# A change to a kernel

A Trainium2 kernel in Tile for eight cores. Each change is traced through the code before it is run; then its result is given, and at the end why.

## The inputs

From the reference program:

~~~python
kernel_name = 'mk_adaln_d1_jaxref_r8_443441'
~~~

The reference program's inputs, by name, type and shape, before any split over the cores:

~~~text
L0_attn_hidden_states: bfloat16 [8, 512, 128]
L0_attn_Wq: bfloat16 [128, 1024]
L0_attn_Wk: bfloat16 [128, 1024]
L0_attn_Wv: bfloat16 [128, 1024]
L0_attn_Wo: bfloat16 [1024, 128]
L0_attn_rel_bias: bfloat16 [32, 16]
L0_ffn_Wg: bfloat16 [8, 128]
L0_ffn_W1: bfloat16 [8, 352, 128]
L0_ffn_W2: bfloat16 [8, 352, 128]
L0_ffn_W3: bfloat16 [8, 128, 352]
L0_c: bfloat16 [8, 128]
L0_wmod: bfloat16 [128, 768]
~~~

## The kernel

This version passes the check below.

~~~python
import ml_dtypes
import numpy as np
from concourse import mybir
import concourse.bass as bass
F = mybir.dt.float32
FR = mybir.dt.float32r
BF = mybir.dt.bfloat16
U32 = mybir.dt.uint32
A = mybir.AluOpType
AF = mybir.ActivationFunctionType
AX = mybir.AxisListType
S, D, H, DK, E, HID = 512, 128, 16, 64, 8, 352
NB, MAXD = 32, 128
SHIFT = 20.0
NEARW = 474
H0 = (0, 128, 224)
GL = 601
RL = 1023
def input_shard_spec():
    ax = ("core_a", "core_b", "hbm")
    return {"L0_attn_hidden_states": (ax, None, None), "L0_c": (ax, None)}
def _bucket(rp):
    rp = np.asarray(rp)
    nb = NB // 2
    ret = (rp > 0).astype(np.int32) * nb
    a = np.abs(rp)
    me = nb // 2
    f = np.maximum(a, 1).astype(np.float32)
    large = me + (np.log(f / np.float32(me)) / np.float32(np.log(MAXD / me)) * np.float32(nb - me)).astype(np.int32)
    large = np.minimum(large, nb - 1)
    return ret + np.where(a < me, a, large)
def _consts():
    n = np.arange(GL)
    oh = np.zeros((NB, GL), np.float32)
    oh[_bucket(383 - n), n] += 1.0
    oh[15] -= 1.0
    dl = np.zeros((NB, 128), np.float32)
    dl[31] += 1.0
    dl[15] -= 1.0
    rel = np.concatenate([oh, dl], 1)
    sel = np.zeros((E, E, 128), np.float32)
    for e in range(E):
        sel[e, e] = 1.0
    return rel, sel.reshape(E, E * 128), np.eye(128, dtype=np.float32)
EBW = {
    0: {0: (0, 218), 1: (0, 256), 2: (0, 256), 3: None},
    1: {0: None, 1: (0, 90), 2: (0, 218), 3: (0, 256)},
}
def kernel(tc, ins, outs):
    nc = tc.nc
    rel_np, sel_np, eye_np = _consts()
    rel_d = nc.inline_tensor(rel_np.astype(ml_dtypes.bfloat16), name="c_rel")
    eye_d = nc.inline_tensor(eye_np, name="c_eye")
    rel2 = np.zeros((NB, RL), np.float32)
    rel2[_bucket(S - 1 - np.arange(RL)), np.arange(RL)] = 1.0
    rel2_d = nc.inline_tensor(rel2, name="c_rel2")
    bex = nc.dram_tensor("bias_rows", [8, 2, 128, RL - 127], F)
    rscr = nc.dram_tensor("r_scratch", [H, RL], F)
    gscr = nc.dram_tensor("g_scratch", [H, GL], F)
    x_in, c_in = ins["L0_attn_hidden_states"], ins["L0_c"]
    PE, ACT, DVE, POOL = (
        mybir.EngineType.PE,
        mybir.EngineType.Activation,
        mybir.EngineType.DVE,
        mybir.EngineType.Pool,
    )
    with tc.sbuf_pool(name="sb", bufs=1) as sb, tc.sbuf_pool(name="wk", bufs=1) as wk, tc.sbuf_pool(
        name="nz", bufs=2
    ) as nz, tc.sbuf_pool(name="fw", bufs=3) as fw, tc.psum_pool(
        name="ps", bufs=1
    ) as ps, tc.sbuf_pool(name="ebp", bufs=3) as ebp, tc.sbuf_pool(name="pp", bufs=5) as pp:
        SP = mybir.EngineType.SP
        EVERY = {PE, ACT, DVE, POOL, SP}
        pro = tc.manual_schedule(engines=EVERY)
        pro.__enter__()
        c_b = sb.tile([128, 1], BF, name="c_b")
        nc.scalar.dma_start(c_b[:], c_in[0:1, :].rearrange("o d -> d o"))
        x_b = sb.tile([128, 4, 128], BF, name="x_b")
        nc.sync.dma_start(x_b[:].rearrange("p (h c) d -> p h c d", h=2), x_in[0].rearrange("(h p c) d -> p h c d", h=2, c=2))
        wmod_b = sb.tile([128, 768], BF, name="wmod_b")
        nc.scalar.dma_start(wmod_b[:], ins["L0_wmod"][:, :])
        nc.scalar.preload_act_table_set("natural_log_exp_and_others")
        eye = sb.tile([128, 128], F, name="eye")
        nc.sync.dma_start(eye[:], eye_d[:, :])
        relc = sb.tile([NB, GL + 128], BF, name="relc")
        nc.gpsimd.dma_start(relc[:], rel_d[:, :])
        rb_b = sb.tile([NB, H], BF, name="rb_b")
        nc.gpsimd.dma_start(rb_b[:], ins["L0_attn_rel_bias"][:, :])
        wq = sb.tile([128, 1024], BF, name="wq")
        nc.sync.dma_start(wq[:], ins["L0_attn_Wq"][:, :])
        wkk = sb.tile([128, 1024], BF, name="wkk")
        nc.sync.dma_start(wkk[:], ins["L0_attn_Wk"][:, :])
        wv = sb.tile([128, 1024], FR, name="wv")
        warm = sb.tile([128, S], BF, name="warm")
        nc.vector.memset(warm[:], 0.0)
        shiftc = sb.tile([128, 1], F, name="shiftc")
        nc.vector.memset(shiftc[:], -SHIFT)
        epsc = sb.tile([128, 1], F, name="epsc")
        nc.vector.memset(epsc[:], 1e-5)
        nhalf = sb.tile([128, 2], F, name="nhalf")
        nc.vector.memset(nhalf[:], -0.5)
        addc = sb.tile([128, 4], F, name="addc")
        nc.vector.memset(addc[:, 0:4:2], 0.0)
        nc.vector.memset(addc[:, 1:4:2], 1.0)
        vt = sb.tile([128, 4, 8, 3, 64], FR, name="vt")
        nc.gpsimd.memset(vt[:, :, :, 1, :].bitcast(F), 1.0)
        iot = sb.tile([128, 2, E], F, name="iot")
        modv = sb.tile([128, 4], F, name="modv")
        gB = sb.tile([128, 128], F, name="gB")
        gB0 = sb.tile([128, 128], F, name="gB0")
        clow = sb.tile([128, H], F, name="clow")
        ot = sb.tile([128, 8, S], FR, name="ot")
        x2 = sb.tile([128, 4, 128], F, name="x2")
        def gtile(shape, name, dt=F):
            return ps.tile(shape, dt, name=name, tag="g", bufs=3)
        def htile(h, shape, name):
            return ps.tile(shape, F, name=name, tag="m") if h else gtile(shape, name)
        wps = ps.tile([128, S], F, name="wps", tag="m")
        def warmup(n):
            for _ in range(n):
                nc.tensor.matmul(wps[:], warm[:, 0:128], warm[:], start=True, stop=True)
        def filler(n, t=None):
            t = t or ps.tile([128, S], F, name="fil", tag="m")
            for _ in range(n):
                nc.tensor.matmul(t[:], warm[:, 0:128], warm[:], start=True, stop=True)
        ec = wk.tile([128, 2], F, name="ec")
        nc.scalar.activation(ec[:, 0:1], c_b[:], AF.Exp, scale=-1.0)
        nc.vector.tensor_scalar(ec[:, 1:2], ec[:, 0:1], 1.0, None, op0=A.add)
        nc.vector.reciprocal(ec[:, 1:2], ec[:, 1:2])
        sc = wk.tile([128, 1], F, name="sc")
        nc.gpsimd.tensor_tensor(sc[:], c_b[:], ec[:, 1:2], op=A.mult)
        scp = wk.tile([128, 2], BF, name="scp")
        nc.gpsimd.tensor_copy(scp[:, 0:1], sc[:])
        nc.gpsimd.tensor_tensor(scp[:, 1:2], sc[:], scp[:, 0:1], op=A.subtract)
        nc.gpsimd.dma_start(wv[:, 0:512], ins["L0_attn_Wv"][:, 0:512])
        st = wk.tile([128, 4, 6], F, name="st")
        mv = wk.tile([128, 4, 2], F, name="mv")
        rs = wk.tile([128, 4], F, name="rs")
        rstd = wk.tile([128, 4], F, name="rstd")
        for h in range(2):
            cs = slice(2 * h, 2 * h + 2)
            for c in (2 * h, 2 * h + 1):
                nc.vector.bn_stats(st[:, c, :], x_b[:, c, :])
            for c in (2 * h, 2 * h + 1):
                nc.vector.bn_aggr(mv[:, c, :], st[:, c, :])
            nc.scalar.activation(rs[:, cs], mv[:, cs, 1], AF.Ln, bias=epsc[:, 0:1])
            nc.scalar.activation(rstd[:, cs], rs[:, cs], AF.Exp, scale=-0.5)
        xh = wk.tile([128, 4, 128], F, name="xh", tag="xh")
        mp = gtile([128, 512], "mp")
        def mod_vectors():
            warmup(9)
            for n, i in enumerate((0, 1, 3, 4)):
                for k in range(2):
                    nc.tensor.matmul(
                        mp[:, n : n + 1], wmod_b[:, i * 128 : (i + 1) * 128], scp[:, k : k + 1], start=(k == 0), stop=(k == 1)
                    )
            warmup(2)
            nc.vector.tensor_tensor(modv[:], mp[:, 0:4], addc[:], op=A.add)
        for c in range(4):
            if c == 2:
                mod_vectors()
            nc.vector.tensor_scalar(
                xh[:, c, :], x_b[:, c, :], mv[:, c, 0:1], rstd[:, c : c + 1], op0=A.subtract, op1=A.mult
            )
        rb = wk.tile([NB, H], F, name="rb")
        gsb = wk.tile([H, GL], F, name="gsb")
        halves = ((0, 301), (301, GL))
        h32 = wk.tile([128, S], F, name="h32", tag="h32")
        hh = sb.tile([128, S], BF, name="hh")
        hl = sb.tile([128, S], BF, name="hl")
        hhr = sb.tile([128, S], BF, name="hhr")
        hlr = sb.tile([128, S], BF, name="hlr")
        hr = sb.tile([128, S], FR, name="hr")
        gps = [gtile([H, 301], "gps"), None]
        for h in range(2):
            hT = gtile([128, 256], "hT")
            for c in range(2):
                nc.tensor.transpose(hT[:, c * 128 : c * 128 + 128], xh[:, 2 * h + c, :], eye[:])
            lo, hi = halves[h]
            if h:
                gps[1] = gtile([H, 301], "gps")
            nc.tensor.matmul(gps[h][:, 0 : hi - lo], rb_b[:], relc[:, lo:hi], start=True, stop=True)
            cols = slice(h * 256, h * 256 + 256)
            nc.scalar.activation(
                h32[:, cols].rearrange("d (p c) -> d c p", c=2),
                hT[:].rearrange("d (c p) -> d c p", c=2),
                AF.Identity,
                bias=modv[:, 0:1],
                scale=modv[:, 1:2],
            )
            nc.vector.tensor_copy(hh[:, cols], h32[:, cols])
            nc.vector.tensor_tensor(hl[:, cols], h32[:, cols], hh[:, cols], op=A.subtract)
        warmup(3)
        for h, (lo, hi) in enumerate(halves):
            nc.scalar.activation(gsb[:, lo:hi], gps[h][:, 0 : hi - lo], AF.Exp)
        nc.sync.dma_start(gscr[:, :], gsb[:])
        nc.gpsimd.tensor_copy(hhr[:], hh[:, ::-1])
        nc.vector.tensor_copy(hlr[:], hl[:, ::-1])
        nc.gpsimd.tensor_copy(hr[:], h32[:, ::-1])
        nc.gpsimd.dma_start(wv[:, 512:1024], ins["L0_attn_Wv"][:, 512:1024])
        nc.vector.tensor_copy(rb[:], rb_b[:])
        for e in range(E):
            nc.gpsimd.memset(iot[:, :, e], float(e))
        vtc = sb.tile([128, 2, 8, 2, 64], FR, name="vtc")
        def low_table():
            mp2 = htile(1, [128, H], "mp2")
            nc.tensor.matmul(mp2[:], relc[:, GL : GL + 128], rb_b[:], start=True, stop=True)
            nc.scalar.activation(clow[:], mp2[:], AF.Exp)
            for a in range(2):
                nc.gpsimd.tensor_copy(
                    vtc[:, a, :, 1 - a, :],
                    clow[:].rearrange("p (i a) -> p a i", a=2)[:, a, :].unsqueeze(2).to_broadcast([128, 8, 64]),
                )
        gaT = sb.tile([128, 1], F, name="gaT")
        scB = wk.tile([128, 2, 128], BF, name="scB", tag="scB")
        def gate_rows():
            for k in range(2):
                nc.gpsimd.tensor_copy(scB[:, k, :], scp[:, k : k + 1].to_broadcast([128, 128]))
        def gate_vectors():
            mp3 = gtile([128, 129], "mp3")
            for k in range(2):
                nc.tensor.matmul(
                    mp3[:, 0:128], scB[:, k, :], wmod_b[:, 5 * 128 : 6 * 128], start=(k == 0), stop=(k == 1), skip_group_check=True
                )
            for k in range(2):
                nc.tensor.matmul(
                    mp3[:, 128:129], wmod_b[:, 2 * 128 : 3 * 128], scp[:, k : k + 1], start=False, stop=(k == 1), skip_group_check=True
                )
            sg2 = wk.tile([128, 129], F, name="sg2")
            nc.vector.tensor_scalar(sg2[:], mp3[:], 0.0, 2.0, op0=A.is_ge, op1=A.mult)
            gn_ = wk.tile([128, 129], F, name="gn_")
            nc.vector.tensor_scalar(gn_[:], mp3[:], -1.0, 0.25, op0=A.mult, op1=A.max)
            nc.vector.tensor_tensor(gn_[:], gn_[:], mp3[:], op=A.max)
            nc.vector.scalar_tensor_tensor(gB[:], sg2[:, 0:128], -1.0, gn_[:, 0:128], op0=A.add, op1=A.mult)
            nc.vector.scalar_tensor_tensor(gaT[:], sg2[:, 128:129], -1.0, gn_[:, 128:129], op0=A.add, op1=A.mult)
        def load_eb(i):
            t = ebp.tile([128, 2, NEARW], F, name="eb")
            g0 = gscr[2 * i : 2 * i + 2, :]
            nc.sync.dma_start(t[:], bass.AP(tensor=g0.tensor, offset=g0.offset, ap=[[1, 128], [GL, 2], [1, NEARW]]))
            return t
        wg_b = sb.tile([E, 128], BF, name="wg_b")
        w3t = sb.tile([128, 3, E, 128], BF, name="w3t")
        w1t = sb.tile([128, E * HID], BF, name="w1t")
        w2t = sb.tile([128, E * HID], BF, name="w2t")
        wo_r = sb.tile([128, 8, 128], FR, name="wo_r")
        wgf = wk.tile([E, 128], F, name="wgf")
        sel8 = wk.tile([8, 4, 2, 64], FR, name="sel8", tag="h32")
        zr = wk.tile([8, 2, 64], F, name="zr")
        def late_loads(n):
            if n == 2:
                nc.sync.dma_start(wg_b[:], ins["L0_ffn_Wg"][:, :])
            if n == 4:
                for u, h0 in enumerate(H0):
                    nc.sync.dma_start_transpose(
                        w3t[:, u, :, :].rearrange("p e d -> p (e d)"),
                        ins["L0_ffn_W3"].rearrange("e d h -> (e d) h")[:, h0 : h0 + 128],
                    )
            if n == 1:
                nc.sync.dma_start_transpose(w1t[:, 0 : E * HID], ins["L0_ffn_W1"].rearrange("e h d -> (e h) d"))
            if n == 3:
                nc.sync.dma_start_transpose(w2t[:, 0 : E * HID], ins["L0_ffn_W2"].rearrange("e h d -> (e h) d"))
        def late_prep(n):
            if n == 2:
                gate_rows()
            if n == 3:
                nc.gpsimd.dma_start(wo_r[:], ins["L0_attn_Wo"].rearrange("(c p) d -> p c d", p=128))
                nc.gpsimd.tensor_copy(wgf[:], wg_b[:])
                nc.gpsimd.memset(onec[:], 1.0)
            if n == 8:
                nc.gpsimd.tensor_copy(gB0[:], gB[:])
                nc.gpsimd.memset(gB0[0 : H0[1] + 128 - H0[2], :], 0.0)
            if n == 12:
                for a in range(2):
                    nc.gpsimd.tensor_copy(
                        sel8[:, :, a, :], eye[0:8, a * 4 : a * 4 + 4].unsqueeze(2).to_broadcast([8, 4, 64])
                    )
        qk_hi = sb.tile([128, 8, 2, S], BF, name="qk_hi")
        qk_lo = sb.tile([128, 8, 2, S], BF, name="qk_lo")
        NQ = S // 2
        def proj_qk(i):
            for m, (w, hs_) in enumerate(((wq, (hh, hl)), (wkk, (hhr, hlr)))):
                pj = gtile([128, S], "prj") if i else psa.tile([128, S], F, name="prj0", tag="sp", bufs=2)
                for n in range(2):
                    nc.tensor.matmul(pj[:], w[:, i * 128 : (i + 1) * 128], hs_[n][:], start=(n == 0), stop=(n == 1))
                nc.scalar.copy(qk_hi[:, i, m, :], pj[:])
                nc.vector.tensor_tensor(qk_lo[:, i, m, :], pj[:], qk_hi[:, i, m, :], op=A.subtract)
        def proj_v(j, half):
            pj = htile(j == 3 and half == 0, [128, S], "prv")
            rev = slice((3 - j) * 128, (4 - j) * 128)
            nc.tensor.matmul(pj[:], hr[:, rev], wv[:, half * 512 : (half + 1) * 512], start=True, stop=True)
            srcv = pj[:].rearrange("p (h u d) -> p h u d", u=2, d=64)
            dst = vt[:, j, half * 4 : half * 4 + 4, 0:3:2, :]
            if j % 2:
                nc.vector.tensor_copy(dst, srcv)
            else:
                nc.scalar.copy(dst, srcv)
            if j == 3:
                hs_ = slice(half * 4, half * 4 + 4)
                for a in range(2):
                    nc.gpsimd.tensor_tensor(
                        vtc[:, a, hs_, a, :],
                        vt[:, 3, hs_, 2 * a, :].bitcast(F),
                        clow[:].rearrange("p (i a) -> p a i", a=2)[:, a, hs_].unsqueeze(2).to_broadcast([128, 4, 64]),
                        op=A.mult,
                    )
        Ps, pvt, ozt = {}, {}, {}
        later = []
        JU = {0: ((0, 1), (2, 3)), 1: ((1, 2), (3, 0))}
        def scores(s, u):
            h, i = s
            q0 = h * NQ
            sp = psa.tile([128, 2, 2, NQ], F, name="sp", tag="sp", bufs=2)
            P = pp.tile([128, 2, 2, NQ], FR, name="P")
            for g, j in enumerate(JU[h][u]):
                for n, (kk, qq) in enumerate(((qk_hi, qk_hi), (qk_lo, qk_hi), (qk_hi, qk_lo))):
                    for a in range(2):
                        r = slice(a * 64, a * 64 + 64)
                        nc.tensor.matmul(
                            sp[:, a, g, :],
                            kk[r, i, 1, (3 - j) * 128 : (4 - j) * 128],
                            qq[r, i, 0, q0 : q0 + NQ],
                            start=(n == 0 and g == 0),
                            stop=(n == 2),
                            skip_group_check=True,
                        )
            nc.scalar.activation(P[:], sp[:], AF.Exp, bias=shiftc[:, 0:1], scale=0.25)
            for g, j in enumerate(JU[h][u]):
                if EBW[h][j]:
                    w = EBW[h][j][1]
                    m0 = q0 - 128 * j + 256
                    args = (P[:, :, g, 0:w], P[:, :, g, 0:w].bitcast(F), ebs[s][:, :, m0 : m0 + w])
                    if (h, j) in ((0, 1), (1, 3)) or (s, j) == ((1, 7), 2):
                        later.append((u, args))
                    else:
                        nc.gpsimd.tensor_tensor(*args, op=A.mult)
            Ps[s, u] = P
        def late_mults(us=(0, 1)):
            for u, args in later:
                if u in us:
                    nc.vector.tensor_tensor(*args, op=A.mult)
            later[:] = [x for x in later if x[0] not in us]
        def pv(s):
            h, i = s
            t = gtile([128, 2, NQ], "pv") if slot_no(s) % 2 and slot_no(s) >= 5 else ps.tile([128, 2, NQ], F, name="pv", tag="m")
            for u in range(2):
                P = Ps.pop((s, u))
                for g, j in enumerate(JU[h][u]):
                    for a in range(2):
                        nc.tensor.matmul(
                            t[:, a, :],
                            (vtc[:, a, i, :, :] if (h, j) == (0, 3) else vt[:, j, i, a : a + 2, :]).rearrange("p u d -> p (u d)"),
                            P[:, a, g, :],
                            start=(u == 0 and g == 0 and a == 0),
                            stop=(u == 1 and g == 1),
                            skip_group_check=True,
                        )
            pvt[s] = t
        def slot_no(s):
            return s[0] * 8 + s[1]
        def evac(s):
            t = pvt.pop(s)
            k = slot_no(s)
            if k % 2 == 0:
                ozt[k // 2] = nz.tile([128, 2, 2, NQ], F, name="oz", bufs=2)
            oz = ozt[k // 2]
            if k == 15:
                nc.scalar.copy(oz[:, k % 2], t[:])
            else:
                nc.vector.tensor_copy(oz[:, k % 2], t[:])
            for dst in ("zr", "zc") if k >= 14 else ("zc",):
                for a in range(2):
                    z = 64 - a * 64
                    row = oz[z : z + 1, k % 2, a, :].rearrange("o (x y) -> o x y", x=4)
                    if dst == "zr":
                        nc.sync.dma_start(zr[a * 4 : a * 4 + 4, k - 14, :], row)
                    else:
                        nc.sync.dma_start(zc[k * 8 + a * 4 : k * 8 + a * 4 + 4, :], row)
        zris = []
        def recip(k):
            if not zris:
                zris.append(wk.tile([8, 2, 64], FR, name="zri", tag="scB"))
            zri = zris[0]
            with nc.allow_low_precision(reason="fp32r matmul operand"):
                nc.vector.reciprocal(zri[:, k - 14, :], zr[:, k - 14, :])
        def spread(k):
            rz = ps.tile([128, 4, NQ // 4], F, name="rz", tag="m")
            for x in range(4):
                nc.tensor.matmul(
                    rz[:, x, :],
                    sel8[:, x, :, :].rearrange("p a d -> p (a d)"),
                    zris[0][:, k - 14, :],
                    start=(x == 0),
                    stop=True,
                    skip_group_check=True,
                )
            inv = rz[:].rearrange("p x y -> p (x y)")
            if k == 15:
                norm_scale(k, inv)
            else:
                rs14 = nz.tile([128, 2, NQ], F, name="lnz", bufs=2)
                nc.scalar.copy(rs14[:, 0, :], inv)
                norm_scale(k, rs14[:, 0, :], nc.gpsimd)
        def norm_scale(k, rz, eng=None):
            h, i = SL[k]
            oz = ozt[k // 2]
            for a in range(2):
                r = slice(a * 64, a * 64 + 64)
                (eng or nc.vector).tensor_tensor(
                    ot[r, i, h * NQ : (h + 1) * NQ].rearrange("k (c p) -> k p c", c=2),
                    oz[r, k % 2, a, :].rearrange("k (p c) -> k p c", c=2),
                    rz[r, :].rearrange("k (p c) -> k p c", c=2),
                    op=A.mult,
                )
        lnzs = {}
        def norm_ln(k):
            oz = ozt[k // 2]
            lnz = nz.tile([128, 2, NQ], F, name="lnz", bufs=2)
            for a in range(2):
                o, z = a * 64, 64 - a * 64
                nc.scalar.activation(lnz[o : o + 64, :, :], oz[z : z + 64, :, a, :], AF.Ln)
            lnzs[k] = lnz
        def norm_exp(k):
            nc.scalar.activation(lnzs[k][:], lnzs[k][:], AF.Exp, scale=-1.0)
        def norm_pair_scale(k):
            for j in range(2):
                norm_scale(k + j, lnzs[k][:, j, :])
        zc = sb.tile([128, NQ // 4], F, name="zc")
        okz = sb.tile([128, 1], F, name="okz")
        okb = sb.tile([H, 1], F, name="okb")
        onec = sb.tile([128, 1], F, name="onec")
        flag = sb.tile([1, 1], mybir.dt.int32, name="flag")
        def in_range(ok, src, lo, hi, shape, name, tag):
            g1 = wk.tile(shape, F, name=name, tag=tag)
            nc.vector.tensor_scalar(g1[:], src[:], lo, None, op0=A.is_ge)
            nc.vector.scalar_tensor_tensor(g1[:], src[:], hi, g1[:], op0=A.is_le, op1=A.mult)
            nc.vector.tensor_reduce(ok[:], g1[:], axis=AX.X, op=A.min)
        def bias_check():
            in_range(okb, gsb, float(np.exp(-30.0)), float(np.exp(30.0)), [H, GL], "gbs", "xh")
        def z_check():
            in_range(okz, zc, 2.0**-60, 2.0**60, [128, NQ // 4], "gzs", "gzs")
        def z_count():
            t = htile(1, [1, 1], "cnt")
            nc.tensor.matmul(t[:], okz[:], onec[:], start=True, stop=False)
            nc.tensor.matmul(t[:], okb[:], onec[0:H, :], start=False, stop=True)
            nc.vector.tensor_scalar(flag[:], t[:], 128.0 + H - 0.5, None, op0=A.is_lt)
        aos = {}
        def wo_part(h, lo, hi):
            if lo == 0:
                aos[h] = gtile([128, NQ], "ao")
            ao = aos[h]
            for i in range(lo, hi):
                nc.tensor.matmul(ao[:], wo_r[:, i, :], ot[:, i, h * NQ : (h + 1) * NQ], start=(i == 0), stop=(i == 7))
        def wo_done(h):
            ao = aos[h]
            aoT = nz.tile([128, NQ], F, name="tmp", tag="tmp")
            if h:
                nc.scalar.activation(aoT[:], ao[:], AF.Identity, scale=gaT[:, 0:1])
            else:
                nc.vector.tensor_scalar(aoT[:], ao[:], gaT[:, 0:1], None, op0=A.mult)
            aos[h] = aoT
        def wo_mm(h):
            wo_part(h, 0, 8)
            wo_done(h)
        h2f = sb.tile([128, S], F, name="h2f")
        h2b = sb.tile([128, S], BF, name="h2b")
        wgT = wk.tile([128, E], F, name="wgT")
        def wg_prep():
            t = gtile([128, E], "wgp")
            nc.tensor.transpose(t[:], wgf[:], eye[0:E, 0:E])
            nc.vector.tensor_copy(wgT[:], t[:])
        xh2s, lns = {}, {}
        wts = sb.tile([128, 4, E], F, name="wts")
        def ln2_a(h):
            aoT = aos.pop(h)
            cs = slice(2 * h, 2 * h + 2)
            at = htile(h, [128, 2, 128], "at")
            for c in range(2):
                nc.tensor.transpose(at[:, c, :], aoT[:, c * 128 : (c + 1) * 128], eye[:])
            nc.vector.tensor_tensor(x2[:, cs, :], at[:], x_b[:, cs, :], op=A.add)
            st = nz.tile([128, 2, 6], F, name="st2")
            for c in range(2):
                nc.vector.bn_stats(st[:, c, :], x2[:, 2 * h + c, :])
            lns[h] = st
        def ln2_s(h):
            st = lns[h]
            mv = nz.tile([128, 2, 2], F, name="mv2")
            for c in range(2):
                nc.vector.bn_aggr(mv[:, c, :], st[:, c, :])
            rs = nz.tile([128, 2], F, name="rs2")
            nc.vector.tensor_scalar(rs[:], mv[:, :, 1], 1e-5, None, op0=A.add)
            rstd = nz.tile([128, 2], F, name="rstd2")
            lns[h] = (mv, rs, rstd)
        def ln2_r(h, act=False):
            mv, rs, rstd = lns[h]
            if act:
                nc.scalar.activation(rs[:], rs[:], AF.Ln)
                nc.scalar.activation(rstd[:], rs[:], AF.Exp, scale=-0.5)
            else:
                nc.gpsimd.tensor_tensor(rstd[:], rs[:], nhalf[:], op=A.pow)
        def ln2_x(h):
            mv, rs, rstd = lns.pop(h)
            xh2 = nz.tile([128, 2, 128], F, name="xh2", bufs=1)
            for c in range(2):
                nc.vector.tensor_scalar(
                    xh2[:, c, :], x2[:, 2 * h + c, :], mv[:, c, 0:1], rstd[:, c : c + 1], op0=A.subtract, op1=A.mult
                )
            xh2s[h] = xh2
        def ln2_b(h):
            xh2 = xh2s.pop(h)
            t = htile(h, [128, NQ], "hT2")
            for c in range(2):
                nc.tensor.transpose(t[:, c * 128 : (c + 1) * 128], xh2[:, c, :], eye[:])
            hs_ = slice(h * NQ, (h + 1) * NQ)
            if h:
                for dst in (h2b, h2f):
                    nc.scalar.activation(dst[:, hs_], t[:], AF.Identity, bias=modv[:, 2:3], scale=modv[:, 3:4])
            else:
                nc.vector.tensor_scalar(h2f[:, hs_], t[:], modv[:, 3:4], modv[:, 2:3], op0=A.mult, op1=A.add)
                nc.vector.tensor_copy(h2b[:, hs_], h2f[:, hs_])
        rts, rbs = {}, {}
        def router_a(h):
            t = gtile([128, 2, E], "scp2")
            for c in range(2):
                nc.tensor.matmul(
                    t[:, c, :], h2f[:, h * NQ + c * 128 : h * NQ + (c + 1) * 128], wgT[:], start=True, stop=True
                )
            rts[h] = t
        def router_b(h):
            t = rts.pop(h)
            scs = nz.tile([128, 2, E], F, name="scs")
            nc.vector.tensor_copy(scs[:], t[:])
            m8 = nz.tile([128, 2, 8], F, name="m8")
            i8 = nz.tile([128, 2, 8], U32, name="i8")
            for c in range(2):
                nc.vector.max(m8[:, c, :], scs[:, c, :])
            for c in range(2):
                nc.vector.max_index(i8[:, c, :], m8[:, c, :], scs[:, c, :])
            rbs[h] = (scs, i8)
        def router_c(h):
            scs, i8 = rbs.pop(h)
            idf = nz.tile([128, 2, 2], F, name="idf")
            nc.gpsimd.tensor_copy(idf[:], i8[:, :, 0:2])
            mk0 = nz.tile([128, 2, E], F, name="mk0")
            mk1 = nz.tile([128, 2, E], F, name="mk1")
            nc.vector.tensor_tensor(mk0[:], iot[:], idf[:, :, 0:1].to_broadcast([128, 2, E]), op=A.is_equal)
            nc.vector.tensor_tensor(mk1[:], iot[:], idf[:, :, 1:2].to_broadcast([128, 2, E]), op=A.is_equal)
            mk = nz.tile([128, 2, E], F, name="mk")
            nc.gpsimd.tensor_tensor(mk[:], mk0[:], mk1[:], op=A.add)
            nc.gpsimd.tensor_tensor(wts[:, 2 * h : 2 * h + 2, :], mk[:], scs[:], op=A.mult)
        chunks = [(e, u, h0) for e in range(E) for u, h0 in enumerate(H0)]
        sgs, acts, ys = {}, {}, {}
        def gate(h, k):
            fine = (h, k) == (1, 11)
            gt = pf.tile([128, 2, NQ], F, name="gt", tag="gt", bufs=2)
            for n in range(2):
                e, u, h0 = chunks[2 * k + n]
                col = e * HID + h0
                nc.tensor.matmul(
                    gt[:, n, :], w1t[:, col : col + 128], h2b[:, h * NQ : (h + 1) * NQ], start=True, stop=True, skip_group_check=True
                )
            sg = fw.tile([128, 2, NQ], BF, name="sg")
            for n in range(2) if fine else ():
                nc.scalar.activation(sg[:, n, :], gt[:, n, :], AF.Silu)
            if not fine:
                nc.scalar.activation(sg[:], gt[:], AF.Silu)
            sgs[h, k] = sg
        def upm(h, k):
            ut = pf.tile([128, 2, NQ], F, name="ut", tag="ut", bufs=2)
            for n in range(2):
                e, u, h0 = chunks[2 * k + n]
                col = e * HID + h0
                nc.tensor.matmul(
                    ut[:, n, :], w2t[:, col : col + 128], h2b[:, h * NQ : (h + 1) * NQ], start=True, stop=True, skip_group_check=True
                )
            act = fw.tile([128, 2, NQ], BF, name="act")
            sg = sgs.pop((h, k))
            if (h, k) == (1, 11):
                for n in range(2):
                    nc.vector.tensor_tensor(act[:, n, :], ut[:, n, :], sg[:, n, :], op=A.mult)
            else:
                nc.vector.tensor_tensor(act[:], ut[:], sg[:], op=A.mult)
            acts[h, k] = act
        def ymm(h, k):
            act = acts.pop((h, k))
            for n in range(2):
                e, u, h0 = chunks[2 * k + n]
                if u == 0:
                    ys[h] = gtile([128, 2, 128], "y")
                y = ys[h]
                for c in range(2):
                    nc.tensor.matmul(
                        y[:, c, :],
                        act[:, n, c * 128 : (c + 1) * 128],
                        w3t[:, u, e, :],
                        start=(u == 0 and c == 0),
                        stop=(u == 2),
                        skip_group_check=True,
                    )
                if u == 2:
                    combine(h, e, y)
        def combine(h, e, y):
            wt = wts[:, 2 * h : 2 * h + 2, :]
            xs = x2[:, 2 * h : 2 * h + 2, :]
            if e >= E - 2 or (h == 1 and e == 3):
                for c in range(2):
                    nc.vector.scalar_tensor_tensor(
                        mine[:, h, c, :] if e == E - 1 else xs[:, c, :],
                        y[:, c, :],
                        wt[:, c, e : e + 1],
                        xs[:, c, :],
                        op0=A.mult,
                        op1=A.add,
                    )
            else:
                yw = fw.tile([128, 2, 128], F, name="yw")
                for c in range(2):
                    nc.scalar.activation(yw[:, c, :], y[:, c, :], AF.Identity, scale=wt[:, c, e : e + 1])
                nc.gpsimd.tensor_tensor(xs, xs, yw[:], op=A.add)
        def w3_group(u):
            w = w3t[:, u, :, :]
            g = gB0 if u == 2 else gB
            nc.vector.tensor_tensor(w, w, g[:].unsqueeze(1).to_broadcast([128, E, 128]), op=A.mult)
        def slow_attention():
            rt = pp.tile([128, 2, 2, NQ], FR, name="P")
            oh2 = rt[0:NB, :, :, :].rearrange("p a b c -> p (a b c)").bitcast(F)[:, 0:RL]
            nc.sync.dma_start(oh2, rel2_d[:, :])
            gt2 = pp.tile([128, 2, 2, NQ], FR, name="P")
            tb = gt2[0:H, :, :, :].rearrange("p a b c -> p (a b c)").bitcast(F)[:, 0:RL]
            for lo, hi in ((0, 512), (512, RL)):
                t = gtile([H, 512], "rtab")
                nc.tensor.matmul(t[:, 0 : hi - lo], rb[:], oh2[:, lo:hi], start=True, stop=True)
                nc.vector.tensor_copy(tb[:, lo:hi], t[:, 0 : hi - lo])
            nc.sync.dma_start(rscr[:, :], tb)
            r0 = rscr[0:1, :]
            nc.sync.dma_start(
                bex.rearrange("i a p n -> p (i a) n"),
                bass.AP(tensor=r0.tensor, offset=r0.offset, ap=[[1, 128], [RL, H], [1, RL - 127]]),
            )
            with tc.For_i(0, 8, 1) as i:
                vs_t = pp.tile([128, 4, 1, 3, 64], FR, name="P")
                nc.vector.tensor_copy(vs_t[:], vt[:, :, bass.ds(i, 1), :, :].bitcast(F))
                qs_t = pp.tile([128, 2, 1, 2, S], BF, name="P")
                nc.vector.tensor_copy(qs_t[:, 0], qk_hi[:, bass.ds(i, 1), :, :])
                nc.vector.tensor_copy(qs_t[:, 1], qk_lo[:, bass.ds(i, 1), :, :])
                for a in range(2):
                    for c in range(4):
                        slow_block(i, a, c, vs_t, qs_t)
        def slow_block(i, a, c, vs_t, qs_t):
            r = slice(a * 64, a * 64 + 64)
            bt = pp.tile([128, 2, 2, NQ], FR, name="P")
            bias = bt[:, 0, :, :].rearrange("p a b -> p (a b)").bitcast(F)
            sc_t = bt[:, 1, :, :].rearrange("p a b -> p (a b)").bitcast(F)
            pt_t = pp.tile([128, 2, 2, NQ], FR, name="P")
            pT = pt_t[:, 0, :, :].rearrange("p a b -> p (a b)")
            d = bass.ds(i, 1)
            nc.sync.dma_start(bias, bex[d, a, :, 128 * c : 128 * c + S].rearrange("o p n -> (o p) n"))
            t = gtile([128, S], "ssc")
            for n, (kk, qq) in enumerate(((0, 0), (1, 0), (0, 1))):
                nc.tensor.matmul(
                    t[:],
                    qs_t[r, qq, 0, 0, c * 128 : (c + 1) * 128],
                    qs_t[r, kk, 0, 1, :],
                    start=(n == 0),
                    stop=(n == 2),
                )
            nc.vector.scalar_tensor_tensor(sc_t, t[:], 0.25, bias, op0=A.mult, op1=A.add)
            mx = nz.tile([128, 4], F, name="smx")
            nc.vector.tensor_reduce(mx[:, 0:1], sc_t, axis=AX.X, op=A.max)
            nc.vector.tensor_scalar(mx[:, 1:2], mx[:, 0:1], -1.0, None, op0=A.mult)
            nc.scalar.activation(bias, sc_t, AF.Exp, bias=mx[:, 1:2])
            nc.vector.tensor_reduce(mx[:, 2:3], bias, axis=AX.X, op=A.add)
            nc.vector.reciprocal(mx[:, 3:4], mx[:, 2:3])
            nc.vector.tensor_scalar(bias, bias, mx[:, 3:4], None, op0=A.mult)
            tt = gtile([128, 4, 128], "spt")
            for n in range(4):
                nc.tensor.transpose(tt[:, n, :], bias[:, n * 128 : (n + 1) * 128], eye[:])
            nc.vector.tensor_copy(pT, tt[:].rearrange("p a b -> p (a b)"))
            o = gtile([128, 128], "spo")
            for n in range(4):
                nc.tensor.matmul(
                    o[:],
                    vs_t[:, 3 - n, 0, a : a + 2, :].rearrange("p u d -> p (u d)"),
                    pT[:, n * 128 : (n + 1) * 128],
                    start=(n == 0),
                    stop=(n == 3),
                )
            h, lo = c // 2, (c % 2) * 64
            nc.vector.tensor_copy(
                ot[r, d, h * NQ : (h + 1) * NQ].rearrange("k o (c p) -> k (o p) c", c=2)[:, lo : lo + 64, :],
                o[r, :].rearrange("k (p c) -> k p c", c=2),
            )
        mine = sb.tile([128, 2, 2, 128], BF, name="mine")
        def ffn_step(h, k):
            if k + 2 < 12:
                gate(h, k + 2)
                upm(h, k + 2)
            elif (h, k) == (0, 10):
                gate(1, 0)
                upm(1, 0)
            ymm(h, k)
        def slow_ffn():
            with tc.For_i(0, E, 1) as e:
                y = gtile([128, 2, 128], "sy")
                for u, h0 in enumerate(H0):
                    t = pf.tile([128, 2, NQ], F, name="sgt", tag="gt", bufs=2)
                    for n, w in enumerate((w1t, w2t)):
                        nc.tensor.matmul(
                            t[:, n, :],
                            w[:, bass.ds(e * HID + h0, 128)],
                            h2b[:, 0:NQ],
                            start=True,
                            stop=True,
                            skip_group_check=True,
                        )
                    sg = pp.tile([128, 2, NQ], BF, name="P")
                    nc.scalar.activation(sg[:, 0, :], t[:, 0, :], AF.Silu)
                    act = pp.tile([128, 2, NQ], BF, name="P")
                    nc.vector.tensor_tensor(act[:, 0, :], t[:, 1, :], sg[:, 0, :], op=A.mult)
                    for c in range(2):
                        nc.tensor.matmul(
                            y[:, c, :],
                            act[:, 0, c * 128 : (c + 1) * 128],
                            w3t[:, u, bass.ds(e, 1), :].rearrange("p o n -> p (o n)"),
                            start=(u == 0 and c == 0),
                            stop=(u == 2),
                            skip_group_check=True,
                        )
                for c in range(2):
                    nc.vector.scalar_tensor_tensor(
                        x2[:, c, :], y[:, c, :], wts[:, c, bass.ds(e, 1)], x2[:, c, :], op0=A.mult, op1=A.add
                    )
            nc.vector.tensor_copy(mine[:, 0, :, :], x2[:, 0:2, :])
            for k in range(1):
                sg = pp.tile([128, 2, NQ], BF, name="P")
                for n, w in enumerate((w1t, w2t)):
                    t = pf.tile([128, 2, NQ], F, name="sgt", tag="gt", bufs=2)
                    for j in range(2):
                        e, u, h0 = chunks[2 * k + j]
                        nc.tensor.matmul(
                            t[:, j, :], w[:, e * HID + h0 : e * HID + h0 + 128], h2b[:, NQ:], start=True, stop=True, skip_group_check=True
                        )
                    if n == 0:
                        nc.scalar.activation(sg[:], t[:], AF.Silu)
                    else:
                        nc.vector.tensor_tensor(acts[1, k][:], t[:], sg[:], op=A.mult)
        every = [sb.tile([128, 8, 256], BF, name=f"every{h}") for h in range(2)]
        def exchange(h, parts):
            w = 128 // parts
            rows = [slice(i * w, (i + 1) * w) for i in range(parts)]
            with tc.collective(
                replica_groups=[list(range(8))], shared_outs=[every[h][r] for r in rows], sems=parts
            ) as cc:
                for r, recv in zip(rows, cc.sems):
                    cc.remote_dma_broadcast_einops(
                        every[h][r],
                        mine[r, h, :, :].rearrange("p c d -> p (c d)"),
                        remote_sem=recv,
                        repeat="R p f -> S p R f",
                    )
                for n, (r, recv) in enumerate(zip(rows, cc.sems)):
                    cc.wait_inc(recv, 16, acquire=[every[h][r]])
                    (nc.scalar if n % 2 else nc.sync).dma_start(
                        outs[0][:, h * NQ + 2 * r.start : h * NQ + 2 * r.stop, :].rearrange(
                            "r (p c) d -> p r (c d)", c=2
                        ),
                        every[h][r],
                    )
        pro.__exit__(None, None, None)
        SL = [(h, i) for h in range(2) for i in range(8)]
        psa_cm = tc.psum_pool(name="psa", bufs=1)
        psa = psa_cm.__enter__()
        ebs = {}
        dums = wk.tile([128, 1], F, name="dums")
        with tc.manual_schedule(engines={PE, ACT, POOL, SP}):
            ebs[0, 0] = load_eb(0)
            ebs[0, 1] = load_eb(1)
            proj_qk(0)
            low_table()
            for j in range(4):
                proj_v(j, 0)
            proj_qk(1)
            dve = tc.manual_schedule(engines={DVE})
            dve.__enter__()
            for n in range(16):
                s = SL[n]
                if n + 2 < 16:
                    ebs[SL[n + 2]] = load_eb(SL[n + 2][1])
                late_loads(n)
                if n == 15:
                    norm_ln(12)
                    norm_exp(12)
                scores(s, 0)
                scores(s, 1)
                if n == 15:
                    nc.scalar.activation(dums[:], shiftc[:], AF.Silu)
                if n < 6:
                    proj_qk(n + 2)
                if 1 <= n < 5:
                    proj_v(n - 1, 1)
                if n >= 1:
                    pv(SL[n - 1])
                    if n == 15:
                        router_a(0)
                        filler(6, gtile([128, S], "fil"))
                    if n == 5:
                        late_mults()
                    evac(SL[n - 1])
                    if n == 15:
                        late_mults((0,))
                        late_mults()
                        router_b(0)
                        router_c(0)
                late_prep(n)
                late_mults()
                if n == 14:
                    ln2_b(0)
                if 3 <= n < 14 and n % 2:
                    norm_ln(n - 3)
                if 4 <= n < 15 and n % 2 == 0:
                    norm_exp(n - 4)
                    norm_pair_scale(n - 4)
                if n == 2:
                    bias_check()
                if n == 5:
                    gate_vectors()
                if n in (7, 10, 11):
                    w3_group((7, 10, 11).index(n))
                if n == 9:
                    wg_prep()
                if n == 11:
                    wo_mm(0)
                if n == 12:
                    ln2_a(0)
                    ln2_s(0)
                if n == 13:
                    ln2_r(0, True)
                    ln2_x(0)
            psa_cm.__exit__(None, None, None)
            pf_cm = tc.psum_pool(name="pf", bufs=1)
            pf = pf_cm.__enter__()
            for m in range(2):
                gate(0, m)
            for m in range(2):
                upm(0, m)
            pv(SL[15])
            recip(14)
            evac(SL[15])
            for j in range(2):
                norm_scale(12 + j, lnzs[12][:, j, :], nc.gpsimd)
            for k in range(12):
                if k == 2:
                    recip(15)
                ffn_step(0, k)
                if k == 0:
                    wo_part(1, 0, 4)
                if k == 1:
                    spread(14)
                if k == 2:
                    wo_part(1, 4, 6)
                    spread(15)
                if k == 4:
                    wo_part(1, 6, 8)
                    wo_done(1)
                if k == 5:
                    ln2_a(1)
                    ln2_s(1)
                    ln2_r(1)
                if k == 6:
                    filler(1)
                    ln2_x(1)
                if k == 8:
                    ln2_b(1)
                    z_check()
                if k == 10:
                    z_count()
            filler(4, gtile([128, S], "fil"))
            unsafe = nc.values_load(flag[0:1, 0:1], min_val=0, max_val=1)
            dve.__exit__(None, None, None)
            with tc.If(unsafe > 0):
                slow_attention()
                for h in range(2):
                    wo_mm(h)
                    ln2_a(h)
                    ln2_s(h)
                    ln2_r(h)
                    ln2_x(h)
                    ln2_b(h)
                router_a(0)
                router_b(0)
                router_c(0)
                nc.scalar.preload_act_table_set("silu_and_others")
                slow_ffn()
            exchange(0, 1)
            with tc.manual_schedule(engines={DVE}):
                gate(1, 1)
                router_a(1)
                router_b(1)
                upm(1, 1)
                router_c(1)
                for k in range(12):
                    ffn_step(1, k)
            exchange(1, 4)
        pf_cm.__exit__(None, None, None)
~~~

## The check

Each version is built for the chip and then run in the instruction-level simulator with its race detector on. The run must end, and the outputs must be finite and agree with the reference within bounds. A version can fail by a data race, a semaphore race, a deadlock, NaN or inf, wrong values, a read of memory that it has not written, or a refusal by the build. The simulator fills memory that was never written with NaN and refuses most reads of bytes that still belong to an earlier tile. Tile gives a tile its slot at its first write; tiles of one tag take their slots in the order in which the code first writes them, while other ready work may be reordered; a deadlock over slots is found when the kernel is built. The race detector takes semaphore waits and drains, with what follows from them, as order. Queue order serves between TensorE's matmuls and transposes, except in the row-tile case below; on another engine it does not order a compute instruction's write after an earlier compute instruction's read, whatever the distance. It also counts as data races, when nothing orders them, two engines on one PSUM bank and 32-partition quadrant, reads included; two matmuls from different row tiles of one tiling mode into one bank and quadrant; and two Pool instructions in which different Q7 cores both read or both write the same 16 partitions, the cores being counted from each operand's start partition. A wait on an engine's compute instruction covers its earlier compute instructions. Most reads of SBUF or PSUM bytes last written under another tensor's name are refused, padding included.

## Change 1, to the kernel above

~~~diff
--- before.py
+++ after.py
@@ -505,15 +505,21 @@
                     xh2[:, c, :], x2[:, 2 * h + c, :], mv[:, c, 0:1], rstd[:, c : c + 1], op0=A.subtract, op1=A.mult
                 )
             xh2s[h] = xh2
-        def ln2_b(h):
+        hT2s = []
+        def ln2_f():
+            nc.scalar.activation(h2f[:, NQ:], hT2s.pop()[:], AF.Identity, bias=modv[:, 2:3], scale=modv[:, 3:4])
+        def ln2_b(h, early=True):
             xh2 = xh2s.pop(h)
             t = htile(h, [128, NQ], "hT2")
             for c in range(2):
                 nc.tensor.transpose(t[:, c * 128 : (c + 1) * 128], xh2[:, c, :], eye[:])
             hs_ = slice(h * NQ, (h + 1) * NQ)
             if h:
-                for dst in (h2b, h2f):
-                    nc.scalar.activation(dst[:, hs_], t[:], AF.Identity, bias=modv[:, 2:3], scale=modv[:, 3:4])
+                nc.scalar.activation(h2b[:, hs_], t[:], AF.Identity, bias=modv[:, 2:3], scale=modv[:, 3:4])
+                if early:
+                    nc.scalar.activation(h2f[:, hs_], t[:], AF.Identity, bias=modv[:, 2:3], scale=modv[:, 3:4])
+                else:
+                    hT2s.append(t)
             else:
                 nc.vector.tensor_scalar(h2f[:, hs_], t[:], modv[:, 3:4], modv[:, 2:3], op0=A.mult, op1=A.add)
                 nc.vector.tensor_copy(h2b[:, hs_], h2f[:, hs_])
@@ -869,10 +875,12 @@
                     filler(1)
                     ln2_x(1)
                 if k == 8:
-                    ln2_b(1)
+                    ln2_b(1, False)
                     z_check()
-                if k == 10:
+                if k == 9:
                     z_count()
+                if k == 11:
+                    ln2_f()
             filler(4, gtile([128, S], "fil"))
             unsafe = nc.values_load(flag[0:1, 0:1], min_val=0, max_val=1)
             dve.__exit__(None, None, None)
~~~

### Trace

1. The diff, hunk by hunk.
 - Hunk 1 adds a list `hT2s` and `ln2_f()`, an ACT activation from the popped PSUM tile into `h2f[:, NQ:]` with `modv[:, 2:3]` and `modv[:, 3:4]`.
 - Hunk 1 also gives `ln2_b` a parameter `early=True`. For h = 1 the `h2b` write stays. The `h2f` write stays if `early`; otherwise the tile `t` is appended to `hT2s`. Tile `t` is `htile(1, ...)`, tag `"m"` of pool `ps`.
 - Hunk 2 calls `ln2_b(1, False)` at k == 8, moves `z_count()` from k == 10 to k == 9, and calls `ln2_f()` at k == 11.

2. Operands of the new activation. Input `hT2s.pop()[:]` is PSUM [128, 256] F, output is SBUF F [128, 256], and bias and scale are [128, 1] columns. ACT may read PSUM by the Trainium skill's PSUM page. The shapes equal those of the removed loop's second trip. Nothing is illegal here.

3. Is `h2f[:, NQ:]` still written before its reader? The fast reader for h = 1 is `router_a(1)`, which stands after `exchange(0, 1)`. `ln2_f()` stands at k == 11 of the earlier loop, so in text the writer comes first, under the same name. The slow branch calls `ln2_b(h)` with `early` at its default, so it writes `h2f` there itself. The list is filled once (k == 8) and popped once (k == 11), so no Python error arises.

4. Is `h2b[:, NQ:]` intact? `gate(1, 0)` and `upm(1, 0)` come from `ffn_step(0, 10)`. ACT writes `h2b` at k == 8, before that. Unchanged.

5. Does `z_count` at k == 9 have its inputs? It reads `okz`, written by `z_check()` at k == 8 on DVE; `okb`, written by `bias_check()` at n == 2; and `onec`, memset in `late_prep(3)`. All precede it in text. `flag` is read by `values_load` after the loop. This closes on those lines.

6. Slots of tag `"m"`. `htile(1, ...)` is `ps.tile(shape, F, name=name, tag="m")` with no `bufs`, and the pool is `tc.psum_pool(name="ps", bufs=1)`. So `"m"` has one slot. Its tiles in the second loop, in code order:
 - k == 1: `rz` from `spread(14)`
 - k == 2: `rz` from `spread(15)`
 - k == 5: `at` from `ln2_a(1)`
 - k == 6: `fil` from `filler(1)`
 - k == 8: `hT2` from `ln2_b(1, False)`
 - k == 9: `cnt` from `z_count`

 Earlier, the last read of `hT2` was the second activation inside `ln2_b`, at k == 8, and `cnt` came at k == 10. Now the last read of `hT2` is in `ln2_f()` at k == 11, after the first write of `cnt` at k == 9.

7. Question: can `cnt` get its slot? Its first write is `nc.tensor.matmul(t[:], okz[:], onec[:], start=True, stop=False)` on PE. The slot is free only when all accessors of `hT2` are done: the two PE transposes, the ACT write of `h2b`, and the ACT activation of `ln2_f()`. So the `cnt` matmul waits for the `ln2_f` activation. That alone is no cycle; it depends on whether ACT can reach `ln2_f` without PE passing `cnt`.

8. Order on the engines. The loop is inside `with tc.manual_schedule(engines={PE, ACT, POOL, SP})`, with DVE added by `dve.__enter__()`. PE and ACT therefore keep the written order here. By hand:
 - k == 8: `ffn_step(0, 8)` issues `gate(0, 10)`, `upm(0, 10)` and `ymm(0, 8)`. Then PE has the two transposes into `hT2`, and ACT has the `h2b` write.
 - k == 9: `ffn_step(0, 9)` issues `gate(0, 11)`, `upm(0, 11)` and `ymm(0, 9)`, all on PE before `cnt`. Then PE has the two `cnt` matmuls. ACT has the two fine Silus of `gate(0, 11)`, which PE has already fed.
 - k == 10: k + 2 = 12 is not below 12, so the branch `elif (h, k) == (0, 10)` runs `gate(1, 0)` and `upm(1, 0)`. (In fact `fine` is `(h, k) == (1, 11)`, so the Silu of `gate(0, 11)` is one whole-tile activation, not two; the order is not affected.) PE has the `gate(1, 0)` matmuls after `cnt`. ACT has `nc.scalar.activation(sg[:], gt[:], AF.Silu)` for them.
 - k == 11: no `gate`; `ymm(0, 11)` on PE. Then ACT has the `ln2_f` activation.

9. Which ACT work lies between the `h2b` write and `ln2_f`? The Silu of `gate(0, 11)` is fed before `cnt`. The combines follow: k == 9 has chunks 18 and 19, which are e = 6 with u = 0 and 1, so no combine. k == 10 has chunks 20 and 21: e = 6 finishes, and `e >= E - 2` sends that to DVE. k == 11 ends e = 7, also on DVE. So the one ACT instruction after PE's `cnt` position and before `ln2_f` is the Silu of `gate(1, 0)`, and that Silu reads `gt` written by PE matmuls which stand after `cnt`.

10. The cycle: PE `cnt` matmul waits for the slot, so for ACT's `ln2_f`. ACT's `ln2_f` stands behind the Silu of `gate(1, 0)`. That Silu waits for PE's `gate(1, 0)` matmuls. Those stand behind PE's `cnt` matmul. Could a spare slot break it? `bufs=1` for tag `"m"` says no. Could ACT take `ln2_f` early, since its data is ready at k == 8? The manual schedule names ACT, so the written order holds. Could PE take `gate(1, 0)` before `cnt`? PE is named too. The cycle stands.

11. Remaining places. `late` users of `"m"` after the loop, such as `ln2_a(1)` in the slow branch, come after this and are not reached. The tile `hT2` is read by ACT alone and has no DVE access, and the next tile in its slot waits for its accessors, so no new bank conflict would come from the delay. The `h2f` half written by `ln2_f` is disjoint from the half that `ln2_b(0)` wrote.

12. Weighing. Every data and operand check closes. The single-slot tag `"m"` asks for `cnt` before the last read of `hT2`, and the fixed orders of PE and ACT put that read behind work which PE cannot reach. This holds on every schedule that the printed lines allow and needs no timing. It would be found when the slots are assigned in the build. The forecast is a deadlock over slots.

Verdict before the run: it deadlocks (chance of passing: 4 in 100).

### Result

The version deadlocked.

~~~text
concourse.bass_interp.DeadlockException: Deadlock detected!
Tile cnt_1569 (needed by I-1570, InstMatmult from kernel.py::443) is waiting for a slot of tag 'm' of pool 'ps' (bufs=1); all of that tag's slots are held by hT2_1546.
If the tiles on a line above must be live at the same time, raise bufs= for their tag or give some of them another tag.
Core 0, ins I-1571, InstMatmult from kernel.py::444 deadlocked waiting for instruction I-1570, InstMatmult from kernel.py::443 to start in instruction I-1571
Core 0, ins I-1572, InstTensorScalarPtr from kernel.py::445 deadlocked waiting for instruction I-1571, InstMatmult from kernel.py::444 to complete in instruction I-1572
Core 0, ins I-1574, InstMatmult from kernel.py::564 deadlocked waiting for instruction I-1571, InstMatmult from kernel.py::444 to start in instruction I-1574
Core 0, ins I-1575, InstMatmult from kernel.py::564 deadlocked waiting for instruction I-1574, InstMatmult from kernel.py::564 to start in instruction I-1575
Core 0, ins I-1577, InstActivation from kernel.py::571 deadlocked waiting for instruction I-1575, InstMatmult from kernel.py::564 to complete in instruction I-1577
Core 0, ins I-1577, InstActivation from kernel.py::571 deadlocked waiting for instruction I-1574, InstMatmult from kernel.py::564 to complete in instruction I-1577
Core 0, ins I-1579, InstMatmult from kernel.py::578 deadlocked waiting for instruction I-1575, InstMatmult from kernel.py::564 to start in instruction I-1579
Core 0, ins I-1580, InstMatmult from kernel.py::578 deadlocked waiting for instruction I-1579, InstMatmult from kernel.py::578 to start in instruction I-1580
Core 0, ins I-1582, InstTensorTensor from kernel.py::587 deadlocked waiting for instruction I-1579, InstMatmult from kernel.py::578 to complete in instruction I-1582
Core 0, ins I-1582, InstTensorTensor from kernel.py::587 deadlocked waiting for instruction I-157
~~~

## Trying a fix

Step 10 found it: I-1570 is its `cnt` matmul, hT2_1546 the holder of tag 'm' (bufs=1), I-1574 and I-1577 `gate(1, 0)`'s matmul and Silu. The message is cut at "I-157". `cnt` needs a slot outside 'm'; tag "g" supplies one, keeping both moves.

~~~diff
--- before.py
+++ after.py
@@ -440,5 +440,5 @@
             in_range(okz, zc, 2.0**-60, 2.0**60, [128, NQ // 4], "gzs", "gzs")
         def z_count():
-            t = htile(1, [1, 1], "cnt")
+            t = gtile([1, 1], "cnt")
             nc.tensor.matmul(t[:], okz[:], onec[:], start=True, stop=False)
             nc.tensor.matmul(t[:], okb[:], onec[0:H, :], start=False, stop=True)
~~~

Tag "g" has three slots. At k == 9 only the `y` of e = 6 must be live beside `cnt`; e = 7 takes the third at k == 10. Older `y` tiles and `ao` have their readers earlier in text, and `flag` frees `cnt` without `ln2_f`. No PSUM bank is added to the eight in use. The new risk is a slot wait of `y` or `fil` on `cnt`, which rests on DVE work already fed. Chance of passing: 93 in 100.

The patched version passed the check.

The pass confirms that `cnt` in tag "g" breaks the cycle, with both moves kept; the patched version was not run on a chip. The patch cures the fault for the check. It gives up keeping `cnt` out of the three "g" slots, which it now shares with `y` and `fil`. Calling `ln2_f()` at k == 9 ahead of `z_count()` would be another place to mend, untested, at the cost of part of the delay.

## Why change 1 failed

The rule is that a tile's first write waits for every reader of the tile that holds its slot, and that engines under `tc.manual_schedule` keep the written order. It comes from the one slot of tag `"m"`, the fixed orders in the code and the message. In the original kernel both reads of `hT2` stood inside `ln2_b` at k == 8, ahead of `cnt` and of the Silu of `gate(1, 0)`.

On a chip. The build stops while the instructions are being ordered, so no program exists and nothing reaches a chip.

The trace in hindsight. The forecast was right, with the right cause. Steps 6 to 10 decided it.

Step 8 is false where it gives ACT "the two fine Silus of `gate(0, 11)`"; `fine = (h, k) == (1, 11)`, so there is one whole-tile Silu, as the same step then corrects. Step 9 recounts correctly.

The failing result settles the questions of step 10: neither queue was reordered past the cycle, and no second slot existed. The patched version passed with `z_count()` still at k == 9 and `ln2_f()` still at k == 11, so the two moves fail only while `cnt` and `hT2` share the one slot.

To carry over. When a change delays the last read of a tile in a single-slot tag, find the next tile of that tag in code order; under a manual schedule, check whether the delayed read stands behind work that waits for instructions queued after that next tile's first write.
